# A change to a kernel

A Trainium2 kernel in raw Bass. Each change is traced through the code before it is run; then its result is given, and at the end why.

## The inputs

From the reference program:

~~~python
kernel_name = 'mk_macaron_d1_jaxref_r8_60652c'
_drawn_inputs = setup_inputs
def setup_inputs(seed: int=0):
    np.random.seed(seed)
    _w = jnp.asarray
    def _L0_attn_setup():
        import jax, jax.numpy as jnp
        import numpy as np
        B, S, D = (4, 256, 128)
        key = jax.random.key(seed)
        k1, k2, k3, k4 = jax.random.split(key, 4)
        x = jax.random.normal(k1, (B, S, D), dtype=jnp.float32)
        Qw = jax.random.normal(k2, (D, D), dtype=jnp.float32) / 40
        Kw = jax.random.normal(k3, (D, D), dtype=jnp.float32) / 40
        Vw = jax.random.normal(k4, (D, D), dtype=jnp.float32) / 40
        return {'x': x, 'Qw': Qw, 'Kw': Kw, 'Vw': Vw}
    _L0_attn_in = _L0_attn_setup()
    def _L0_ffn_setup():
        import jax, jax.numpy as jnp
        import numpy as np
        B, S, D, H, E = (2, 256, 128, 512, 8)
        key = jax.random.key(seed)
        k0, k1, k2, k3 = jax.random.split(key, 4)
        x = jax.random.normal(k0, (B, S, D), dtype=jnp.float32)
        router_w = jax.random.normal(k1, (E, D), dtype=jnp.float32) * 0.02
        w1 = jax.random.normal(k2, (E, D, H), dtype=jnp.float32) * 0.02
        w2 = jax.random.normal(k3, (E, H, D), dtype=jnp.float32) * 0.02
        return {'x': x, 'router_w': router_w, 'w1': w1, 'w2': w2}
    _L0_ffn_in = _L0_ffn_setup()
    _d = {'L0_attn_x': _L0_attn_in['x'], 'L0_attn_Qw': _L0_attn_in['Qw'], 'L0_attn_Kw': _L0_attn_in['Kw'], 'L0_attn_Vw': _L0_attn_in['Vw'], 'L0_ffn_router_w': _L0_ffn_in['router_w'], 'L0_ffn_w1': _L0_ffn_in['w1'], 'L0_ffn_w2': _L0_ffn_in['w2']}
    _x0 = _d['L0_attn_x']
    _d['L0_attn_x'] = jax.random.normal(jax.random.fold_in(jax.random.key(seed), 1), (4, 512, 128), dtype=_x0.dtype)
    del _x0
    return _d
def setup_inputs(seed=0):
    import zlib
    import numpy as np
    out = dict(_drawn_inputs(seed))
    spreads = {}
    factors = {'L0_attn_Qw': 8.0, 'L0_attn_Kw': 8.0}
    for name, (base, spread) in spreads.items():
        noise = np.random.default_rng([zlib.crc32(name.encode()), seed]).standard_normal(out[name].shape)
        drawn = base * np.exp(spread * noise) if base else spread * noise
        out[name] = jnp.asarray(drawn.astype(out[name].dtype))
    for name, factor in factors.items():
        out[name] = (out[name] * factor).astype(out[name].dtype)
    return out
~~~

## The kernel

This version passes the check below. Parts that the changes do not touch are left out, as marked.

~~~python
from contextlib import ExitStack
from itertools import chain
import concourse.bass as bass
from concourse import mybir
F32 = mybir.dt.float32
BF16 = mybir.dt.bfloat16
F16 = mybir.dt.float16
I32 = mybir.dt.int32
ALU = mybir.AluOpType
ACT = mybir.ActivationFunctionType
AX = mybir.AxisListType.X
P = 128
D = 128
H = 512
E = 8
TOP = 2
BATCH, SEQ = 4, 512
TILES = BATCH * SEQ // P
GROUPS = 2
GT = TILES // GROUPS
HALF = GT // 2
HC = H // P
MAX_BLOCKS = (GT * P * TOP + (P - 1) * E) // P
OFFSETS = 4
BLOCKS = GROUPS * MAX_BLOCKS
PACK = 4
PACK_SIZES = [1, 2] + [PACK] * 10 + [2, 1]
assert sum(PACK_SIZES[:7]) == MAX_BLOCKS and sum(PACK_SIZES) == BLOCKS
PACKS = len(PACK_SIZES)
GROUP_PACKS = PACKS // GROUPS
PACK_STARTS = [m * BLOCKS + sum(PACK_SIZES[:n]) for m in range(2) for n in range(PACKS)]
LAST_PACKS = 2 * PACKS - GROUP_PACKS
H_BANKS = 4
WIDE_BUFS = 8
PACK_BUFS = 3
FETCH_SEMS = 4
FILL_PARTS = 4
LN_EPS = 1e-5
TOPK_EPS = 1e-9
SCORE_SCALE = float(D) ** -0.5
MASKED = -3.0e38
RSQRT_MAGIC = float(0x5F3759DF)
NEWTON_STEPS = 3
def macaron(nc, x, q_w, k_w, v_w, router_w, w1, w2, out):
    with ExitStack() as ctx:
        def sb(name, shape, dt=F32):
            return ctx.enter_context(nc.sbuf_tensor(name, shape, dt))
        def sem(name):
            return ctx.enter_context(nc.semaphore(name))
        xn_rows = [nc.dram_tensor(f"xn_rows{g}", (GT * P, D), F32).ap() for g in range(GROUPS)]
        slots_out = [nc.dram_tensor(f"slots_out{g}", (MAX_BLOCKS * P, D), F32).ap() for g in range(GROUPS)]
        ROWS = TOP * GT * P
        final_rows = nc.dram_tensor("final_rows", (GROUPS * ROWS + MAX_BLOCKS * P, D), F32).ap()
        WIDE = D + 1
        slots_in = [nc.dram_tensor(f"slots_in{g}", (MAX_BLOCKS * P, WIDE), F32).ap() for g in range(GROUPS)]
        w1_sb, w2_sb = sb("w1_sb", [P, E * H]), sb("w2_sb", [P, E * H])
        qw, kw, vw = sb("qw", [P, D]), sb("kw", [P, D]), sb("vw", [P, D])
        qw_kw_T, qk_w = sb("qw_kw_T", [P, 2 * D]), sb("qk_w", [P, D])
        router_rows, router_T = sb("router_rows", [E, D]), sb("router_T", [P, E])
        ident, ident16 = sb("ident", [P, P]), sb("ident16", [P, P], BF16)
        before16 = sb("before16", [P, P], BF16)
        ones16 = sb("ones16", [P, P], BF16)
# ... lines 63 to 68 left out
        numbered = sb("numbered", [P, MAX_BLOCKS, WIDE])
        xs = sb("xs", [P, TILES, D])
        xn_numbered = [[sb(f"xn_numbered{g}{k}", [P, GT, WIDE]) for k in range(TOP)] for g in range(GROUPS)]
# ... lines 72 to 87 left out
        over = sb("over", [P, E, GT])
# ... lines 89 to 103 left out
        row_of = sb("row_of", [P, BLOCKS], I32)
# ... lines 105 to 109 left out
        QT = [sb(f"QT{h}", [P, SEQ]) for h in range(2)]
        V = [sb(f"V{h}", [P, HALF, D]) for h in range(2)]
# ... lines 112 to 115 left out
        bank = [ctx.enter_context(nc.psum_tensor(f"bank{k}", [P, 512], F32)) for k in range(8)]
        xT_ps, y_ps = bank[0], (bank[1], bank[4])
        h_ps = (bank[2], bank[3], bank[5], bank[6])
        def h_of(c):
            return h_ps[c % BLOCKS % H_BANKS]
# ... lines 121 to 125 left out
        UNIT_BANKS = 6
# ... lines 127 to 143 left out
        row_known, third_returned = sem("row_known"), sem("third_returned")
# ... lines 145 to 148 left out
        x_fetched = [sem(f"x_fetched{k}") for k in range(FETCH_SEMS)]
        x_loaded = [sem(f"x_loaded{k}") for k in range(PACK_BUFS)]
        y_stored = [sem(f"y_stored{k}") for k in range(PACK_BUFS)]
        xT_ready, xT_copied = sem("xT_ready"), sem("xT_copied")
        w1_copied = sem("w1_copied")
        h_ready, act_ready = sem("h_ready"), sem("act_ready")
        y_ready, y_copied = sem("y_ready"), sem("y_copied")
        def pair(name):
            return [sem(f"{name}{h}") for h in range(2)]
# ... lines 158 to 167 left out
        NORM_OF_ROUTE = [0, 1, 3, 5]
        NORM_OF_ATTEND = [2, 4]
        CENTRED = [NORM_OF_ROUTE[0], NORM_OF_ROUTE[2]]
        NORMS_IN_ORDER = [NORM_OF_ROUTE[1], NORM_OF_ATTEND[0], NORM_OF_ATTEND[1], NORM_OF_ROUTE[3]]
        NT_BANKS = {NORM_OF_ROUTE[0]: (0, 1), NORM_OF_ROUTE[1]: (5, 6), NORM_OF_ROUTE[2]: (6, 2),
                    NORM_OF_ROUTE[3]: (5, 6), NORM_OF_ATTEND[0]: (6, 3), NORM_OF_ATTEND[1]: (6, 3)}
        def nT_ps(n, h):
            return bank[NT_BANKS[n][h]]
        def unit_ps(i, h):
            return bank[(2 * i + h) % UNIT_BANKS]
        def group_of_norm(n):
            return NORM_OF_ROUTE.index(n) % GROUPS if n in NORM_OF_ROUTE else NORM_OF_ATTEND.index(n)
        TRANSPOSES_BESIDE = 1
        LOGITS_BESIDE = 4
        RANKS_BESIDE = 7
        SECOND_COPIES_BESIDE = 3, 5
        FIRST_TRANSPOSES_BESIDE = 0, 1
        COPIES_BESIDE = 0, 1
        FIRST_LOGITS_BESIDE = 4
        FIRST_RANKS_BESIDE = 9
        FIRST_ROWS_BESIDE = 15
        FIRST_FILL = 6
        TURN_W_BESIDE, QK_W_BESIDE = 19, 21
        FIRST_PIECES = (0, 1, 5, 6, 7, 10, 11, 12, 13, 14, 15, 16)
        FIRST_COMBINES = (36, 39, 42, 45)
        FIRST_NORM = 46
        RSTD_OF_ROWS = {0: 1, 2: 4}
        FIRST_RETURN = 11
        FIRST_RETURN_WAITS = (29, 33, 37, 41)
        FETCHED_AMID = ((11,), (12, 13), (), ())
        LAST_SCATTER_WAITS = {3: 12, 6: 15}
        RETURNED_AHEAD = 2
        RETURN_WAITS = {2: 18, 3: 20, 4: 22, 5: 25}
        THIRD_LOADED_BEFORE = 2 * PACKS - 1
        LAST_COMBINES = (37, 39, 41, 43)
        def blocks_of(n):
            return range(PACK_STARTS[n], PACK_STARTS[n] + PACK_SIZES[n % PACKS])
        def pack_of(c):
            return max(n for n in range(2 * PACKS) if PACK_STARTS[n] <= c)
        def group_of_pack(n):
            return n // GROUP_PACKS % GROUPS
        def rows_of_pack(n):
            first = PACK_STARTS[n] % MAX_BLOCKS
            return slice(first * P, (first + len(blocks_of(n))) * P)
        def transfers_until(n, first, sems):
            return sum(len(blocks_of(p)) for p in range(first, n + 1) if p % sems == n % sems)
        def packs_until(n, first):
            return len([p for p in range(first, n + 1) if p % PACK_BUFS == n % PACK_BUFS])
        def first_product_at(m):
            for n in range(m * PACKS, (m + 1) * PACKS):
                yield n, min(1, len(blocks_of(n)) - 1)
        def offset_reader(eng, regs, m):
            known = {}
            def at(c):
                b = c - m * BLOCKS
                if b % MAX_BLOCKS % OFFSETS == 0:
                    if b == MAX_BLOCKS:
                        eng.wait_ge(routed, GROUPS * (m + 1))
                    n = min(OFFSETS, MAX_BLOCKS - b % MAX_BLOCKS)
                    eng.load(regs[:n], expert_at[0:1, b:b + n])
                    for j in range(n):
                        known[c + j] = eng.snap(regs[j], min_val=0, max_val=(E - 1) * H)
                return known[c]
            return at
        @block.sync
        def _(sp):
# ... lines 234 to 250 left out
            def load(n):
                k, size = n % PACK_BUFS, len(blocks_of(n))
                if n >= PACKS + PACK_BUFS:
                    sp.wait_ge(row_known, n - PACKS - PACK_BUFS + 1)
                source = slots_in[group_of_pack(n)][rows_of_pack(n), :]
                sp.dma_start(xb_pack[k][:, 0:size, :], source.rearrange("(j p) d -> p j d", p=P)
                             ).then_inc(x_loaded[k], 16)
            def store(n):
                k, size = n % PACK_BUFS, len(blocks_of(n))
                sp.wait_ge(y_copied, n + 1)
                there = slots_out[group_of_pack(n)][rows_of_pack(n), :].rearrange("(j p) d -> p j d", p=P)
                sp.dma_start(there, yb_pack[k][:, 0:size, :]).then_inc(y_stored[k], 16)
            def fill_part(n):
                q, table = n % FILL_PARTS, slots_in[n // FILL_PARTS].rearrange("(p n) d -> p n d", p=P)
                if n == 0:
                    sp.wait_ge(numbered_set, TOP * GROUPS + 2)
                first, end = q * MAX_BLOCKS // FILL_PARTS, (q + 1) * MAX_BLOCKS // FILL_PARTS
                sp.dma_start(table[:, first:end, :], numbered[:, first:end, :]).then_inc(slots_numbered, 16)
            def load_final(g):
                tiles = final_rows[g * ROWS:(g + 1) * ROWS, :].rearrange("(p n) d -> p (n d)", p=P)
                for q in range(GT // 2):
                    part = slice(2 * q * TOP * D, 2 * (q + 1) * TOP * D)
                    sp.dma_start(y_rows[g][:, 2 * q:2 * q + 2].rearrange("p t k d -> p (t k d)"),
                                 tiles[:, part]).then_inc(final_loaded[g][q], 16)
            for n in range(PACKS):
                store(n)
                if FIRST_FILL <= n < FIRST_FILL + FILL_PARTS:
                    fill_part(2 * (n - FIRST_FILL))
                    fill_part(2 * (n - FIRST_FILL) + 1)
            sp.wait_ge(scattered[0], 16 * TOP * GT)
            load(PACKS)
            load(PACKS + 1)
            for n in range(PACKS + 2, 2 * PACKS):
                if n == LAST_PACKS:
                    sp.wait_ge(scattered[1], 16 * TOP * GT)
                if n == THIRD_LOADED_BEFORE:
                    sp.wait_ge(third_returned, 16 * MAX_BLOCKS)
# ... lines 288 to 290 left out
            def store_out(t):
                sp.wait_ge(combined, TILES + t + 2)
                sp.dma_start(o_tiles[:, t:t + 2, :], xs[:, t:t + 2, :]).then_inc(out_stored, 16)
            for t in range(0, GT, 2):
                store_out(t)
            for n in range(2 * PACKS - PACK_BUFS, 2 * PACKS):
                sp.wait_ge(final_stored[n % PACK_BUFS], 16 * transfers_until(n, LAST_PACKS, PACK_BUFS))
            load_final(1)
            for t in range(GT, TILES, 2):
# ... lines 300 to 302 left out
        def _(pool):
# ... lines 304 to 309 left out
            pool.affine_select(out=ident[:], in_=ident[:], compare_op=ALU.not_equal, fill=1.0, base=0,
                               pattern=[[-1, P]], channel_multiplier=1).then_inc(ident_set, 1)
            pool.wait_ge(consts, 4)
            pool.affine_select(out=ident16[:], in_=ident16[:], compare_op=ALU.not_equal, fill=1.0, base=0,
                               pattern=[[-1, P]], channel_multiplier=1).then_inc(consts, 1)
            pool.affine_select(out=before16[:], in_=before16[:], compare_op=ALU.is_gt, fill=0.0, base=0,
                               pattern=[[1, P]], channel_multiplier=-1).then_inc(consts, 1)
            pool.affine_select(out=causal16[:], in_=causal16[:], compare_op=ALU.is_ge, fill=MASKED, base=0,
                               pattern=[[-1, P]], channel_multiplier=1).then_inc(consts, 1)
            pool.iota(rev_e[:], [[-1, E]], base=E, channel_multiplier=0,
                      allow_small_or_imprecise_dtypes=True).then_inc(consts, 1)
            pool.iota(block_floor[:], [[0, E], [P, GT]], base=0, channel_multiplier=0,
                      allow_small_or_imprecise_dtypes=True).then_inc(consts, 1)
            pool.iota(any_block_no[:], [[1, MAX_BLOCKS]], base=0, channel_multiplier=0,
                      allow_small_or_imprecise_dtypes=True).then_inc(consts, 1)
            pool.iota(col_no[:], [[1, P]], base=0, channel_multiplier=0,
                      allow_small_or_imprecise_dtypes=True).then_inc(consts, 1)
            pool.iota(token_row[:], [[0, TOP], [1, GT]], base=0, channel_multiplier=GT,
                      allow_small_or_imprecise_dtypes=True).then_inc(consts, 1)
            pool.iota(block_no[:], [[1, MAX_BLOCKS], [0, E - 1]], base=0, channel_multiplier=0,
                      allow_small_or_imprecise_dtypes=True).then_inc(consts, 1)
            for g in range(GROUPS):
                for k in range(TOP):
                    pool.iota(xn_numbered[g][k][:, :, D], [[TOP, GT]], base=g * ROWS + k, channel_multiplier=TOP * GT,
                              allow_small_or_imprecise_dtypes=True).then_inc(numbered_set, 1)
            pool.iota(numbered[:, :, D], [[1, MAX_BLOCKS]], base=GROUPS * ROWS, channel_multiplier=MAX_BLOCKS,
                      allow_small_or_imprecise_dtypes=True).then_inc(numbered_set, 1)
            def normalise_rows(r):
                g = r % GROUPS
                if r == 2:
                    pool.wait_ge(xn_stored[0], 16)
                pool.wait_ge(rstd_ready, RSTD_OF_ROWS[r])
                for t in range(GT):
                    n = g * GT + t
                    pool.tensor_scalar(xn[g][:, t, :], xs[:, n, :], moments[:, n, 0:1], rstd[:, n:n + 1],
                                       ALU.subtract, ALU.mult).then_inc(xn_ready, 1)
            def gather_in(n):
                g = group_of_pack(n)
                if n in (0, GROUP_PACKS):
                    pool.wait_ge(xn_stored[g], 16)
                    pool.wait_ge(rows_known, g + 1)
                if n > 2:
                    pool.wait_ge(xT_ready, n - 1)
                for c in blocks_of(n):
                    b = c % MAX_BLOCKS
                    pool.indirect_dma_start(
                        xb_first[:, b, :], None, xn_rows[g],
                        bass.IndirectOffsetOnAxis(ap=row_in[g][:, b:b + 1], axis=0)).then_inc(x_fetched[n % FETCH_SEMS], 16)
            def scatter(r):
                g = r % GROUPS
                pool.wait_ge(slotted, r + 1)
                for t in range(GT):
                    if r == 3 and t in LAST_SCATTER_WAITS:
                        pool.wait_ge(h_ready, BLOCKS + LAST_SCATTER_WAITS[t])
                    for k in range(TOP):
                        pool.indirect_dma_start(
                            slots_in[g], bass.IndirectOffsetOnAxis(ap=slot_of[g][:, k, t:t + 1], axis=0),
                            xn_numbered[g][k][:, t, :], None).then_inc(scattered[g], 16)
            def gather(p):
                g = p % GROUPS
                end = (p + 1) * GROUP_PACKS
                for n in range(end - PACK_BUFS, end):
                    pool.wait_ge(y_stored[n % PACK_BUFS], 16 * packs_until(n, 0))
                for t in range(GT):
                    for k in range(TOP):
                        pool.indirect_dma_start(
                            y_rows[g][:, t, k, :], None, slots_out[g],
                            bass.IndirectOffsetOnAxis(ap=slot_of[g][:, k, t:t + 1], axis=0)
                        ).then_inc(gathered[g][t], 16)
                        yield
            def store_final(n):
                pool.wait_ge(row_known, n - PACKS + 1)
                pool.wait_ge(y_copied, n + 1)
                for j, c in enumerate(blocks_of(n)):
                    b = c - BLOCKS
                    rows, stored = ((y_third[:, b, :], third_returned) if n < LAST_PACKS else
                                    (yb_pack[n % PACK_BUFS][:, j, :], final_stored[n % PACK_BUFS]))
                    pool.indirect_dma_start(
                        final_rows, bass.IndirectOffsetOnAxis(ap=row_of[:, b:b + 1], axis=0),
                        rows, None).then_inc(stored, 16)
            def some_of(transfers, count):
                for _ in range(count):
                    next(transfers, None)
            normalise_rows(0)
            for n in range(FIRST_RETURN):
                gather_in(n)
            returning = gather(0)
            for i in range(GT // 2):
                pool.wait_ge(h_ready, FIRST_RETURN_WAITS[i])
                some_of(returning, TOP * GT // 4)
                for n in FETCHED_AMID[i]:
                    gather_in(n)
            for _ in chain(returning, gather(1)):
                pass
            normalise_rows(2)
            pool.wait_ge(xn_ready, 2 * GT)
            pool.wait_ge(slots_numbered, 16 * 2 * FILL_PARTS)
            pool.wait_ge(second_copied[0], 2)
            scatter(2)
            for n in range(PACKS, PACKS + RETURNED_AHEAD):
                store_final(n)
            pool.wait_ge(second_copied[1], 2)
            scatter(3)
            for n in range(PACKS + RETURNED_AHEAD, 2 * PACKS):
                if n - PACKS in RETURN_WAITS:
                    pool.wait_ge(h_ready, BLOCKS + RETURN_WAITS[n - PACKS])
                store_final(n)
        @block.scalar
        def _(sc):
            def copy_nT(n, h):
                g, idx = group_of_norm(n), 2 * n + h
                sc.wait_ge(nT_written, idx + 1)
                nc.scalar.copy(nT[g][:, h, :], nT_ps(n, h)[:]).then_inc(nT_copied, 1)
            def centre(r, h):
                sc.wait_ge(neg_mean_ready, r + h + 1)
                if r:
                    sc.wait_ge(nT_written, h + 1)
                for t in range(HALF):
                    n = (r % GROUPS) * GT + h * HALF + t
                    nc.scalar.activation(centred[h][:, t, :], xs[:, n, :], ACT.Identity,
                                         bias=neg_mean[:, n:n + 1]).then_inc(centred_ready, 1)
            def exp_logits(r):
                sc.wait_ge(shifted_ready, r + 1)
                nc.scalar.activation(expd[:], shifted[:], ACT.Exp).then_inc(expd_ready, 1)
            offset_regs = [sc.alloc_register(f"offset_act{n}") for n in range(OFFSETS)]
            def expert_phase(m, beside):
                end = (m + 1) * BLOCKS
                sc.wait_ge(routed, GROUPS * m + 1)
                offset = offset_reader(sc, offset_regs, m)
                def copy_w1(c):
                    if c >= WIDE_BUFS:
                        sc.wait_ge(h_ready, c - WIDE_BUFS + 1)
                    nc.scalar.copy(w1_block[c % WIDE_BUFS][:], w1_sb[:, bass.ds(offset(c), H)]).then_inc(w1_copied, 1)
                def gelu(c):
                    sc.wait_ge(h_ready, c + 1)
                    if c >= WIDE_BUFS:
                        sc.wait_ge(y_ready, pack_of(c - WIDE_BUFS) + 1)
                    nc.scalar.activation(act[c % WIDE_BUFS][:], h_of(c)[:], ACT.Gelu).then_inc(act_ready, 1)
                first = m * BLOCKS
                copy_w1(first)
                copy_w1(first + 1)
                beside(0)
                beside(1)
                copy_w1(first + 2)
                copy_w1(first + 3)
                for c in range(first, end):
                    gelu(c)
                    if c + H_BANKS < end:
                        copy_w1(c + H_BANKS)
                    beside(c - first + 2)
            def project(a):
                for h in range(2):
                    sc.wait_ge(q_written[h], a + 1)
                    nc.scalar.copy(QT[h][:], q_ps[h][:]).then_inc(q_copied[h], 1)
            def attend(a):
                def soften(i, h):
                    n, t, w = HALF * a + i, GT * a + HALF * h + i, (i + 1) * P
                    sc.wait_ge(bias_ready[h], n + 1)
                    if n >= 2:
                        sc.wait_ge(pT_written[h], n - 1)
                    nc.scalar.activation(probs[h][n % 2][:, 0:w], unit_ps(i, h)[:, 0:w], ACT.Exp,
                                         bias=neg_max[:, t:t + 1],
                                         accum_out=row_sum[:, t:t + 1]).then_inc(exped[h], 1)
                def copy_pT(i, h):
                    n, w = HALF * a + i, (i + 1) * P
                    sc.wait_ge(pT_written[h], n + 1)
                    if n:
                        sc.wait_ge(o_written[h], n)
                    nc.scalar.copy(probs_T[h][:, 0:w], unit_ps(i, h)[:, 0:w]).then_inc(pT_copied[h], 1)
                units = [(i, h) for i in range(HALF) for h in range(2)]
                soften(*units[0])
                soften(*units[1])
                for u in range(GT):
                    if u + 2 < GT:
                        soften(*units[u + 2])
                    copy_pT(*units[u])
            def copy_for_second_pick(g, h):
                tiles = slice(h * HALF, (h + 1) * HALF)
                nc.scalar.copy(xn_numbered[g][1][:, tiles, 0:D], xn[g][:, tiles, :]).then_inc(second_copied[g], 1)
            def copy_both(n):
                copy_nT(n, 0)
                copy_nT(n, 1)
# ... lines 492 to 502 left out
            def copy_beside(s):
                if s in COPIES_BESIDE:
                    copy_nT(NORM_OF_ROUTE[1], COPIES_BESIDE.index(s))
# ... lines 506 to 520 left out
            def route_last(s):
                if s == TRANSPOSES_BESIDE:
                    copy_nT(NORM_OF_ROUTE[3], 0)
                if s == TRANSPOSES_BESIDE + 1:
                    copy_nT(NORM_OF_ROUTE[3], 1)
                if s in SECOND_COPIES_BESIDE:
                    copy_for_second_pick(1, SECOND_COPIES_BESIDE.index(s))
# ... lines 528 to 530 left out
        def _(dve):
# ... lines 532 to 536 left out
            def then(ins):
                ins.then_inc(dve_step, 1)
                steps[0] += 1
                dve.wait_ge(dve_step, steps[0])
                return ins
            def aggregate():
                if unaggregated:
                    t, count = unaggregated.pop()
                    dve.wait_ge(counted, count)
                    return v.bn_aggr(moments[:, t, :], stats[t // GT][:, t % GT, :])
            def tile_stats(t):
                v.bn_stats(stats[t // GT][:, t % GT, :], xs[:, t, :]).then_inc(counted, 1)
                counts[0] += 1
                aggregate()
                unaggregated.append((t, counts[0]))
            ln_work = var_eps, half_bits, rstd, newton
            def mean_of(r, h):
                pending = aggregate()
                if pending:
                    then(pending)
                first = (r % GROUPS) * GT + h * HALF
                v.tensor_scalar(neg_mean[:, first:first + HALF], moments[:, first:first + HALF, 0], -1.0, None,
                                ALU.mult).then_inc(neg_mean_ready, 1)
            def rstd_of(first, n):
                pending = aggregate()
                if pending:
                    then(pending)
                var_eps, half_bits, rstd, newton = (a[:, first:first + n] for a in ln_work)
                then(v.tensor_scalar(var_eps, moments[:, first:first + n, 1], LN_EPS, None, ALU.add))
                then(v.tensor_scalar(half_bits, var_eps.bitcast(I32), 1, None, ALU.logical_shift_right))
                then(v.tensor_scalar(rstd.bitcast(I32), half_bits, -1.0, RSQRT_MAGIC, ALU.mult, ALU.add))
                yield
                for k in range(NEWTON_STEPS):
                    if k == 2:
                        yield
                    then(v.tensor_tensor(newton, rstd, rstd, ALU.mult))
                    then(v.scalar_tensor_tensor(newton, newton, -0.5, var_eps, ALU.mult, ALU.mult))
                    better = v.scalar_tensor_tensor(rstd, newton, 1.5, rstd, ALU.add, ALU.mult)
                    if k < NEWTON_STEPS - 1:
                        then(better)
                better.then_inc(rstd_ready, 1)
                rstds[0] += 1
                dve.wait_ge(rstd_ready, rstds[0])
                yield
            def normalise(n):
                g = group_of_norm(n)
                there = xn[g] if n in NORM_OF_ROUTE else xa[g]
                if n == NORM_OF_ROUTE[3]:
                    dve.wait_ge(xn_stored[1], 16)
                for t in range(GT):
                    if t == HALF:
                        yield
                    v.tensor_scalar(there[:, t, :], xs[:, g * GT + t, :], moments[:, g * GT + t, 0:1],
                                    rstd[:, g * GT + t:g * GT + t + 1],
                                    ALU.subtract, ALU.mult).then_inc(normed, 1)
                dve.wait_ge(normed, (NORMS_IN_ORDER.index(n) + 1) * GT)
                yield
            def per_tile(a):
                return a.unsqueeze(2).to_broadcast([P, GT, E])
            def pick_top(scores, chosen):
                then(v.tensor_tensor(key[:], scores[:], per_tile(top[:]), ALU.is_equal))
                then(v.tensor_tensor(key[:], key[:], rev_e[:].unsqueeze(1).to_broadcast([P, GT, E]), ALU.mult))
                then(v.tensor_reduce(best[:], key[:], AX, ALU.max))
                then(v.tensor_tensor(chosen[:], key[:], per_tile(best[:]), ALU.is_equal))
            def route(r):
                g = r % GROUPS
                dve.wait_ge(logits_ready, r + 1)
# ... lines 604 to 660 left out
                if r < GROUPS:
                    dve.wait_ge(rows_written, r + 1)
                    v.tensor_copy(row_in[g][:], row_ps).then_inc(rows_known, 1)
                    yield
            def gates(r):
                g = r % GROUPS
                dve.wait_ge(expd_ready, r + 1)
                then(v.tensor_reduce(den[:], expd[:], AX, ALU.add))
                then(v.reciprocal(prob1[:], den[:]))
                then(v.tensor_tensor(work[:], expd[:], pick2[:], ALU.mult))
                then(v.tensor_reduce(prob2[:], work[:], AX, ALU.add))
                yield
                then(v.tensor_tensor(prob2[:], prob2[:], prob1[:], ALU.mult))
                then(v.scalar_tensor_tensor(den[:], prob1[:], TOPK_EPS, prob2[:], ALU.add, ALU.add))
                then(v.reciprocal(den[:], den[:]))
                then(v.scalar_tensor_tensor(gate[g][:, 0, :], prob1[:], 0.5, den[:], ALU.mult, ALU.mult))
                then(v.scalar_tensor_tensor(gate[g][:, 1, :], prob2[:], 0.5, den[:], ALU.mult, ALU.mult))
                yield
            def rest(pieces):
                for _ in pieces:
                    pass
            def expert_phase(m, beside):
                first = m * BLOCKS
                def copy_xT(n):
                    columns = slice(0, len(blocks_of(n)) * P)
                    dve.wait_ge(xT_ready, n + 1)
                    if n >= 2:
                        dve.wait_ge(h_ready, PACK_STARTS[n - 1])
                    v.tensor_copy(xT_pack[n % 2][:, columns], xT_ps[:, columns]).then_inc(xT_copied, 1)
                    if m:
                        b, size, rows = PACK_STARTS[n] - BLOCKS, len(blocks_of(n)), xb_pack[n % PACK_BUFS]
                        v.tensor_copy(row_of[:, b:b + size], rows[:, 0:size, D]).then_inc(row_known, 1)
                def copy_y(n):
                    size = len(blocks_of(n))
                    here = yb_pack[n % PACK_BUFS][:, 0:size, :]
                    dve.wait_ge(y_ready, n + 1)
                    if n >= LAST_PACKS + PACK_BUFS:
                        dve.wait_ge(final_stored[n % PACK_BUFS],
                                    16 * transfers_until(n - PACK_BUFS, LAST_PACKS, PACK_BUFS))
                    elif n >= LAST_PACKS:
                        dve.wait_ge(y_stored[n % PACK_BUFS], 16 * packs_until(n - PACKS // PACK_BUFS * PACK_BUFS, 0))
                    elif n >= PACKS:
                        b = PACK_STARTS[n] - BLOCKS
                        here = y_third[:, b:b + size, :]
                    elif n >= PACK_BUFS:
                        dve.wait_ge(y_stored[n % PACK_BUFS], 16 * packs_until(n - PACK_BUFS, 0))
                    v.tensor_copy(here.rearrange("p j d -> p (j d)"),
                                  y_ps[n % 2][:, 0:size * D]).then_inc(y_copied, 1)
                copy_xT(m * PACKS)
                beside(0)
                beside(1)
                for n, turn_at in first_product_at(m):
                    for j, c in enumerate(blocks_of(n)):
                        beside(c - first + 2)
                        if j == turn_at and n + 1 < (m + 1) * PACKS:
                            copy_xT(n + 1)
                    if n > m * PACKS:
                        copy_y(n - 1)
                copy_y((m + 1) * PACKS - 1)
            def combine(p, tiles):
                g = p % GROUPS
                for k in range(TOP):
                    for n, t in enumerate(tiles):
                        tile = xs[:, g * GT + t, :]
                        if k:
                            dve.wait_ge(dve_step, steps[0] - len(tiles) + n + 1)
                        elif p >= GROUPS:
                            dve.wait_ge(final_loaded[g][t // 2], 16)
                        else:
                            dve.wait_ge(gathered[g][t], 16 * TOP)
                        add = v.scalar_tensor_tensor(tile, y_rows[g][:, t, k, :], gate[g][:, k, t:t + 1], tile,
                                                     ALU.mult, ALU.add)
                        add.then_inc(combined if k else dve_step, 1)
                    if not k:
                        steps[0] += len(tiles)
            def combine_and_count(p, tiles):
                combine(p, tiles)
                for t in tiles:
                    dve.wait_ge(combined, p * GT + t + 1)
                    tile_stats(p * GT + t)
            def pair_of(q):
                return range(2 * q, 2 * q + 2)
            def copy_values(a):
                for h in range(2):
                    dve.wait_ge(v_written[h], a + 1)
                    v.tensor_copy(V[h][:].rearrange("p t d -> p (t d)"), v_ps[h][:]).then_inc(v_copied[h], 1)
            def turned_weights():
                dve.wait_ge(w_turned, 1)
                v.tensor_copy(qw_kw_T[:], qw_kw_T_ps).then_inc(w_T_copied, 1)
            def scaled_product():
                dve.wait_ge(qk_w_written, 1)
                v.tensor_scalar(qk_w[:], qk_w_ps, SCORE_SCALE, None, ALU.mult).then_inc(qk_w_copied, 1)
            def attend(a, beside):
                def maxima(i, h):
                    n, t, w = HALF * a + i, GT * a + HALF * h + i, (i + 1) * P
                    dve.wait_ge(scored[h], n + 1)
                    v.reduce_max(neg_max[:, t:t + 1], unit_ps(i, h)[:, 0:w], AX, negate=True).then_inc(bias_ready[h], 1)
                def finish(i, h):
                    n, t = HALF * a + i, GT * a + HALF * h + i
                    dve.wait_ge(exped[h], n + 1)
                    then(v.reciprocal(row_inv[:, t:t + 1], row_sum[:, t:t + 1]))
                    dve.wait_ge(o_written[h], n + 1)
                    v.scalar_tensor_tensor(xs[:, t, :], unit_ps(i, h)[:, 0:D], row_inv[:, t:t + 1],
                                           xs[:, t, :], ALU.mult, ALU.add).then_inc(attended[h], 1)
                    beside(2 * i + h)
                    dve.wait_ge(attended[h], n + 1)
                    tile_stats(t)
                units = [(i, h) for i in range(HALF) for h in range(2)]
                for u in range(3):
                    maxima(*units[u])
                for u in range(GT):
                    if u + 3 < GT:
                        maxima(*units[u + 3])
                    finish(*units[u])
# ... lines 775 to 791 left out
            def beside_first(s):
                if s in FIRST_PIECES:
                    next(pieces)
                if s == TURN_W_BESIDE + 1:
                    turned_weights()
                if s == QK_W_BESIDE + 1:
                    scaled_product()
                if s in FIRST_COMBINES:
                    combine_and_count(0, pair_of(FIRST_COMBINES.index(s)))
                if s >= FIRST_NORM:
                    next(norm_pieces, None)
            expert_phase(0, beside_first)
            rest(pieces)
            rest(norm_pieces)
            rest(gates(1))
            copy_values(0)
            attend(0, lambda u: combine_and_count(1, pair_of(u // 2 - 2)) if u in (4, 6) else None)
            for h in range(2):
                mean_of(2, h)
            for q in range(2, 4):
                combine_and_count(1, pair_of(q))
            rest(rstd_of(0, TILES))
            rest(normalise(NORM_OF_ATTEND[1]))
            pieces = route(2)
            for _ in range(3):
                next(pieces)
            copy_values(1)
            rest(pieces)
            attend(1, lambda u: None)
            pieces = chain(rstd_of(GT, GT), normalise(NORM_OF_ROUTE[3]), gates(2), iter([None]), route(3))
            for _ in range(4):
                next(pieces)
            def beside_last(s):
                if s < MAX_BLOCKS:
                    next(pieces, None)
                if s in LAST_COMBINES:
                    combine(2, pair_of(LAST_COMBINES.index(s)))
            expert_phase(1, beside_last)
            rest(gates(3))
            for q in range(GT // 2):
                combine(3, pair_of(q))
        @block.tensor
        def _(pe):
            offset_regs = [pe.alloc_register(f"offset_pe{n}") for n in range(OFFSETS)]
# ... lines 836 to 852 left out
            def transpose_both(n):
                transpose_normed(n, 0)
                transpose_normed(n, 1)
            def logits(r):
                g, n = r % GROUPS, NORM_OF_ROUTE[r]
                if r:
                    pe.wait_ge(routed, r)
                    pe.wait_ge(rows_known, min(r, GROUPS))
                for h in range(2):
                    pe.wait_ge(nT_copied, 2 * n + h + 1)
                    for t in range(HALF):
                        c = (h * HALF + t) * E
                        mm = nc.tensor.matmul(logit_ps[:, c:c + E], nT[g][:, h, t * P:(t + 1) * P], router_T[:],
                                              start=True, stop=True)
                mm.then_inc(logits_ready, 1)
            def ranks(r):
                pe.wait_ge(picked_ready, r + 1)
                flat = picked16[:].rearrange("p t e -> p (t e)")
                nc.tensor.matmul(rank_ps, before16[:], flat, start=True, stop=True, skip_group_check=True)
                for k in range(1, GT):
                    nc.tensor.matmul(rank_ps[:, k * E:GT * E], ones16[:], flat[:, 0:(GT - k) * E],
                                     start=False, stop=True, skip_group_check=True)
                for t in range(GT):
                    mm = nc.tensor.matmul(count_ps, ones16[:], picked16[:, t, :], start=(t == 0), stop=(t == GT - 1))
                mm.then_inc(ranked, 1)
            def rows(g):
                pe.wait_ge(one_hots, TOP * (g + 1))
                for j in range(TOP * GT):
                    mm = nc.tensor.matmul(row_ps, at_row16[:, j, :], block_rows16[:, j, :],
                                          start=(j == 0), stop=(j == TOP * GT - 1))
                mm.then_inc(rows_written, 1)
            def expert_phase(m, norm_beside, beside):
                first, last_pack = m * BLOCKS, (m + 1) * PACKS - 1
                offset = offset_reader(pe, offset_regs, m)
                def turn(n):
                    if m:
                        pe.wait_ge(x_loaded[n % PACK_BUFS], 16 * packs_until(n, PACKS))
                    else:
                        pe.wait_ge(x_fetched[n % FETCH_SEMS], 16 * transfers_until(n, 0, FETCH_SEMS))
                    if n:
                        pe.wait_ge(xT_copied, n)
                    for j, c in enumerate(blocks_of(n)):
                        tokens = xb_pack[n % PACK_BUFS][:, j, 0:D] if m else xb_first[:, c % MAX_BLOCKS, :]
                        mm = nc.tensor.transpose(xT_ps[:, j * P:(j + 1) * P], tokens, ident[:])
                    mm.then_inc(xT_ready, 1)
                def first_product(n, j):
                    c = PACK_STARTS[n] + j
                    pe.wait_ge(xT_copied, n + 1)
                    pe.wait_ge(w1_copied, c + 1)
                    if c >= H_BANKS:
                        pe.wait_ge(act_ready, c - H_BANKS + 1)
                    if c - first in (2, 3):
                        pe.wait_ge(nT_copied, 2 * norm_beside + c - first - 1)
                    for q in range(HC):
                        mm = nc.tensor.matmul(h_of(c)[:, q * P:(q + 1) * P],
                                              w1_block[c % WIDE_BUFS][:, q * P:(q + 1) * P],
                                              xT_pack[n % 2][:, j * P:(j + 1) * P], start=True, stop=True)
                    mm.then_inc(h_ready, 1)
                def second_product(n, j):
                    c = PACK_STARTS[n] + j
                    at = offset(c)
                    pe.wait_ge(act_ready, c + 1)
                    if j == 0 and n >= 2:
                        pe.wait_ge(y_copied, n - 1)
                    for q in range(HC):
                        mm = nc.tensor.matmul(y_ps[n % 2][:, j * D:(j + 1) * D],
                                              act[c % WIDE_BUFS][:, q * P:(q + 1) * P],
                                              w2_sb[:, bass.ds(at + q * D, D)], start=(q == 0), stop=(q == HC - 1),
                                              skip_group_check=True)
                    if c + 1 == PACK_STARTS[n] + len(blocks_of(n)):
                        mm.then_inc(y_ready, 1)
                pe.wait_ge(routed, GROUPS * m + 1)
                turn(m * PACKS)
                beside(0)
                beside(1)
                for n, turn_at in first_product_at(m):
                    behind = len(blocks_of(n - 1)) if n > m * PACKS else 0
                    for j in range(max(len(blocks_of(n)), behind)):
                        if j < len(blocks_of(n)):
                            first_product(n, j)
                        if j == turn_at and n < last_pack:
                            turn(n + 1)
                        if j < behind:
                            second_product(n - 1, j)
                        if j < len(blocks_of(n)):
                            beside(PACK_STARTS[n] + j - first + 2)
                for j in range(len(blocks_of(last_pack))):
                    second_product(last_pack, j)
            def turn_weights():
                pe.wait_ge(attn_w_in, 48)
                pe.wait_ge(rows_known, GROUPS)
                nc.tensor.transpose(qw_kw_T_ps[:, 0:D], qw[:], ident[:])
                nc.tensor.transpose(qw_kw_T_ps[:, D:2 * D], kw[:], ident[:]).then_inc(w_turned, 1)
            def multiply_weights():
                pe.wait_ge(w_T_copied, 1)
                nc.tensor.matmul(qk_w_ps, qw_kw_T[:, 0:D], qw_kw_T[:, D:2 * D], start=True,
                                 stop=True).then_inc(qk_w_written, 1)
            def project(a):
                for h in range(2):
                    pe.wait_ge(nT_copied, 2 * NORM_OF_ATTEND[a] + h + 1)
                    nc.tensor.matmul(q_ps[h][:], qk_w[:], nT[a][:, h, :], start=True, stop=True).then_inc(q_written[h], 1)
                for h in range(2):
                    for t in range(HALF):
                        mm = nc.tensor.matmul(v_ps[h][:, t * D:(t + 1) * D], nT[a][:, h, t * P:(t + 1) * P], vw[:],
                                              start=True, stop=True)
                    mm.then_inc(v_written[h], 1)
            def attend(a):
                def score(i, h):
                    n, w, u = HALF * a + i, (i + 1) * P, 2 * i + h
                    pe.wait_ge(q_copied[h], a + 1)
                    if u in (2, 3):
                        pe.wait_ge(v_copied[h], a + 1)
                    if u >= UNIT_BANKS:
                        pe.wait_ge(attended[h], n - 2)
                    here = unit_ps(i, h)
                    nc.tensor.matmul(here[:, 0:w], QT[h][:, i * P:w], nT[a][:, h, 0:w], start=True, stop=True,
                                     skip_group_check=True)
                    nc.tensor.matmul(here[:, i * P:w], ident16[:], causal16[:], start=False, stop=True,
                                     skip_group_check=True).then_inc(scored[h], 1)
                def transpose_probs(i, h):
                    n = HALF * a + i
                    pe.wait_ge(exped[h], n + 1)
                    for j in range(i + 1):
                        mm = nc.tensor.transpose(unit_ps(i, h)[:, j * P:(j + 1) * P],
                                                 probs[h][n % 2][:, j * P:(j + 1) * P], ident[:])
                    mm.then_inc(pT_written[h], 1)
                def mix(i, h):
                    n = HALF * a + i
                    pe.wait_ge(pT_copied[h], n + 1)
                    if not i:
                        pe.wait_ge(v_copied[h], a + 1)
                    for j in range(i + 1):
                        mm = nc.tensor.matmul(unit_ps(i, h)[:, 0:D], probs_T[h][:, j * P:(j + 1) * P], V[h][:, j, :],
                                              start=(j == 0), stop=(j == i))
                    mm.then_inc(o_written[h], 1)
                units = [(i, h) for i in range(HALF) for h in range(2)]
                for u in range(3):
                    score(*units[u])
                transpose_probs(*units[0])
                for u in range(GT):
                    if u + 3 < GT:
                        score(*units[u + 3])
                    if u + 1 < GT:
                        transpose_probs(*units[u + 1])
                    mix(*units[u])
# ... lines 998 to 1007 left out
            def route_second(s):
# ... lines 1009 to 1018 left out
                if s == QK_W_BESIDE:
                    multiply_weights()
            expert_phase(0, NORM_OF_ROUTE[1], route_second)
            pe.wait_ge(y_copied, PACKS)
            pe.wait_ge(qk_w_copied, 1)
            transpose_both(NORM_OF_ATTEND[0])
            project(0)
            attend(0)
            for h in range(2):
                pe.wait_ge(attended[h], HALF)
            transpose_both(NORM_OF_ROUTE[2])
            logits(2)
            transpose_both(NORM_OF_ATTEND[1])
            project(1)
            ranks(2)
            attend(1)
            for h in range(2):
                pe.wait_ge(attended[h], 2 * HALF)
            def route_last(s):
                if s == TRANSPOSES_BESIDE:
                    transpose_normed(NORM_OF_ROUTE[3], 0)
                if s == TRANSPOSES_BESIDE + 1:
                    transpose_normed(NORM_OF_ROUTE[3], 1)
                if s == LOGITS_BESIDE:
                    logits(3)
                if s == RANKS_BESIDE:
                    ranks(3)
            expert_phase(1, NORM_OF_ROUTE[3], route_last)
_INS = ['L0_attn_x', 'L0_attn_Qw', 'L0_attn_Kw', 'L0_attn_Vw', 'L0_ffn_router_w', 'L0_ffn_w1', 'L0_ffn_w2']
def kernel(**inputs):
# ... lines 1049 to 1054 left out
    for name in _INS:
        a = _np.ascontiguousarray(inputs[name])
        arrays[f"in_{name}"] = a
        args.append(nc.dram_tensor(f"in_{name}", a.shape, _mybir.dt.from_np(a.dtype), kind="ExternalInput").ap())
    out = nc.dram_tensor("out", inputs['L0_attn_x'].shape, _mybir.dt.float32, kind="ExternalOutput").ap()
# ... lines 1060 to 1063 left out
~~~

## The check

Each version is built for the chip and then run in the instruction-level simulator with its race detector on. The run must end, and the outputs must be finite and agree with the reference within bounds. A version can fail by a data race, a semaphore race, a deadlock, NaN or inf, wrong values, a read of memory that it has not written, or a refusal by the build. The simulator fills memory that was never written with NaN and refuses most reads of bytes that still belong to an earlier tile. The race detector takes semaphore waits and drains, with what follows from them, as order. Queue order serves between TensorE's matmuls and transposes, except in the row-tile case below; on another engine it does not order a compute instruction's write after an earlier compute instruction's read, whatever the distance. It also counts as data races, when nothing orders them, two engines on one PSUM bank and 32-partition quadrant, reads included; two matmuls from different row tiles of one tiling mode into one bank and quadrant; and two Pool instructions in which different Q7 cores both read or both write the same 16 partitions, the cores being counted from each operand's start partition. A wait on an engine's compute instruction covers its earlier compute instructions. Most reads of SBUF or PSUM bytes last written under another tensor's name are refused, padding included.

## Change 1, to the kernel above

~~~diff
--- before.py
+++ after.py
@@ -50,7 +50,7 @@
         xn_rows = [nc.dram_tensor(f"xn_rows{g}", (GT * P, D), F32).ap() for g in range(GROUPS)]
         slots_out = [nc.dram_tensor(f"slots_out{g}", (MAX_BLOCKS * P, D), F32).ap() for g in range(GROUPS)]
         ROWS = TOP * GT * P
-        final_rows = nc.dram_tensor("final_rows", (GROUPS * ROWS + MAX_BLOCKS * P, D), F32).ap()
+        final_rows = [nc.dram_tensor(f"final_rows{g}", (ROWS + MAX_BLOCKS * P, D), F32).ap() for g in range(GROUPS)]
         WIDE = D + 1
         slots_in = [nc.dram_tensor(f"slots_in{g}", (MAX_BLOCKS * P, WIDE), F32).ap() for g in range(GROUPS)]
         w1_sb, w2_sb = sb("w1_sb", [P, E * H]), sb("w2_sb", [P, E * H])
@@ -178,8 +178,9 @@
         def group_of_norm(n):
             return NORM_OF_ROUTE.index(n) % GROUPS if n in NORM_OF_ROUTE else NORM_OF_ATTEND.index(n)
         TRANSPOSES_BESIDE = 1
-        LOGITS_BESIDE = 4
-        RANKS_BESIDE = 7
+        LOGITS_BESIDE = 3
+        RANKS_BESIDE = 5
+        LAST_PIECES = {0: 1, 3: 1, 4: 2, 5: 1, 6: 1, 7: 1}
         SECOND_COPIES_BESIDE = 3, 5
         FIRST_TRANSPOSES_BESIDE = 0, 1
         COPIES_BESIDE = 0, 1
@@ -192,11 +193,10 @@
         FIRST_COMBINES = (36, 39, 42, 45)
         FIRST_NORM = 46
         RSTD_OF_ROWS = {0: 1, 2: 4}
-        FIRST_RETURN = 11
-        FIRST_RETURN_WAITS = (29, 33, 37, 41)
-        FETCHED_AMID = ((11,), (12, 13), (), ())
+        FETCH_WAITS = {3: 1, 4: 3, 5: 6, 6: 8, 8: 15, 9: 18, 10: 20, 11: 23, 12: 26}
+        FIRST_RETURN_WAITS = (31, 34, 36)
         LAST_SCATTER_WAITS = {3: 12, 6: 15}
-        RETURNED_AHEAD = 2
+        RETURNED_AHEAD = 0
         RETURN_WAITS = {2: 18, 3: 20, 4: 22, 5: 25}
         THIRD_LOADED_BEFORE = 2 * PACKS - 1
         LAST_COMBINES = (37, 39, 41, 43)
@@ -267,7 +267,7 @@
                 first, end = q * MAX_BLOCKS // FILL_PARTS, (q + 1) * MAX_BLOCKS // FILL_PARTS
                 sp.dma_start(table[:, first:end, :], numbered[:, first:end, :]).then_inc(slots_numbered, 16)
             def load_final(g):
-                tiles = final_rows[g * ROWS:(g + 1) * ROWS, :].rearrange("(p n) d -> p (n d)", p=P)
+                tiles = final_rows[g][0:ROWS, :].rearrange("(p n) d -> p (n d)", p=P)
                 for q in range(GT // 2):
                     part = slice(2 * q * TOP * D, 2 * (q + 1) * TOP * D)
                     sp.dma_start(y_rows[g][:, 2 * q:2 * q + 2].rearrange("p t k d -> p (t k d)"),
@@ -330,9 +330,9 @@
                       allow_small_or_imprecise_dtypes=True).then_inc(consts, 1)
             for g in range(GROUPS):
                 for k in range(TOP):
-                    pool.iota(xn_numbered[g][k][:, :, D], [[TOP, GT]], base=g * ROWS + k, channel_multiplier=TOP * GT,
+                    pool.iota(xn_numbered[g][k][:, :, D], [[TOP, GT]], base=k, channel_multiplier=TOP * GT,
                               allow_small_or_imprecise_dtypes=True).then_inc(numbered_set, 1)
-            pool.iota(numbered[:, :, D], [[1, MAX_BLOCKS]], base=GROUPS * ROWS, channel_multiplier=MAX_BLOCKS,
+            pool.iota(numbered[:, :, D], [[1, MAX_BLOCKS]], base=ROWS, channel_multiplier=MAX_BLOCKS,
                       allow_small_or_imprecise_dtypes=True).then_inc(numbered_set, 1)
             def normalise_rows(r):
                 g = r % GROUPS
@@ -348,8 +348,12 @@
                 if n in (0, GROUP_PACKS):
                     pool.wait_ge(xn_stored[g], 16)
                     pool.wait_ge(rows_known, g + 1)
-                if n > 2:
-                    pool.wait_ge(xT_ready, n - 1)
+                if g:
+                    pool.wait_ge(xT_ready, pack_of(blocks_of(n)[-1] - MAX_BLOCKS) + 1)
+                if n >= FETCH_SEMS:
+                    pool.wait_ge(x_fetched[n % FETCH_SEMS], 16 * transfers_until(n - FETCH_SEMS, 0, FETCH_SEMS))
+                if n in FETCH_WAITS:
+                    pool.wait_ge(h_ready, FETCH_WAITS[n])
                 for c in blocks_of(n):
                     b = c % MAX_BLOCKS
                     pool.indirect_dma_start(
@@ -385,20 +389,19 @@
                     rows, stored = ((y_third[:, b, :], third_returned) if n < LAST_PACKS else
                                     (yb_pack[n % PACK_BUFS][:, j, :], final_stored[n % PACK_BUFS]))
                     pool.indirect_dma_start(
-                        final_rows, bass.IndirectOffsetOnAxis(ap=row_of[:, b:b + 1], axis=0),
+                        final_rows[group_of_pack(n)], bass.IndirectOffsetOnAxis(ap=row_of[:, b:b + 1], axis=0),
                         rows, None).then_inc(stored, 16)
             def some_of(transfers, count):
                 for _ in range(count):
                     next(transfers, None)
             normalise_rows(0)
-            for n in range(FIRST_RETURN):
+            for n in range(PACKS):
                 gather_in(n)
             returning = gather(0)
             for i in range(GT // 2):
-                pool.wait_ge(h_ready, FIRST_RETURN_WAITS[i])
+                if i:
+                    pool.wait_ge(h_ready, FIRST_RETURN_WAITS[i - 1])
                 some_of(returning, TOP * GT // 4)
-                for n in FETCHED_AMID[i]:
-                    gather_in(n)
             for _ in chain(returning, gather(1)):
                 pass
             normalise_rows(2)
@@ -813,17 +816,18 @@
             rest(rstd_of(0, TILES))
             rest(normalise(NORM_OF_ATTEND[1]))
             pieces = route(2)
-            for _ in range(3):
+            for _ in range(5):
                 next(pieces)
             copy_values(1)
             rest(pieces)
-            attend(1, lambda u: None)
-            pieces = chain(rstd_of(GT, GT), normalise(NORM_OF_ROUTE[3]), gates(2), iter([None]), route(3))
+            pieces = gates(2)
+            attend(1, lambda u: next(pieces, None))
+            pieces = chain(rstd_of(GT, GT), normalise(NORM_OF_ROUTE[3]), route(3))
             for _ in range(4):
                 next(pieces)
             def beside_last(s):
-                if s < MAX_BLOCKS:
-                    next(pieces, None)
+                for _ in range(LAST_PIECES.get(s, 0)):
+                    next(pieces)
                 if s in LAST_COMBINES:
                     combine(2, pair_of(LAST_COMBINES.index(s)))
             expert_phase(1, beside_last)
@@ -947,10 +951,11 @@
                 pe.wait_ge(w_T_copied, 1)
                 nc.tensor.matmul(qk_w_ps, qw_kw_T[:, 0:D], qw_kw_T[:, D:2 * D], start=True,
                                  stop=True).then_inc(qk_w_written, 1)
-            def project(a):
+            def project(a, between=lambda: None):
                 for h in range(2):
                     pe.wait_ge(nT_copied, 2 * NORM_OF_ATTEND[a] + h + 1)
                     nc.tensor.matmul(q_ps[h][:], qk_w[:], nT[a][:, h, :], start=True, stop=True).then_inc(q_written[h], 1)
+                between()
                 for h in range(2):
                     for t in range(HALF):
                         mm = nc.tensor.matmul(v_ps[h][:, t * D:(t + 1) * D], nT[a][:, h, t * P:(t + 1) * P], vw[:],
@@ -1029,8 +1034,7 @@
             transpose_both(NORM_OF_ROUTE[2])
             logits(2)
             transpose_both(NORM_OF_ATTEND[1])
-            project(1)
-            ranks(2)
+            project(1, between=lambda: ranks(2))
             attend(1)
             for h in range(2):
                 pe.wait_ge(attended[h], 2 * HALF)
~~~

### Trace

**Step 1, the hunks in order.**
- `final_rows` becomes two DRAM tensors of ROWS + MAX_BLOCKS*P rows.
- `LOGITS_BESIDE` 4→3, `RANKS_BESIDE` 7→5, and a new `LAST_PIECES`.
- `FETCH_WAITS` replaces `FIRST_RETURN` and `FETCHED_AMID`. The return waits become (31, 34, 36), and `RETURNED_AHEAD` becomes 0.
- `load_final`, the two iotas and `store_final` use per-group numbering.
- `gather_in` drops `xT_ready >= n-1` and gains waits on `xT_ready` (group 1), `x_fetched` and `h_ready`.
- Pool fetches all 14 packs before returning rows.
- DVE: `route(2)` runs five pieces before `copy_values(1)`, `gates(2)` moves into `attend(1)`, and `beside_last` follows `LAST_PIECES`.
- PE: `ranks(2)` moves between the q and v products.

**Step 2, numbers.** GT=8, MAX_BLOCKS=3064//128=23, BLOCKS=46, PACKS=14, ROWS=2048. First-phase packs start at 0,1,3,7,11,15,19,23,27,31,35,39,43,45.

**Step 3, can an index leave the split tensors?** A real row is k+16p+2t, at most 1+2032+14=2047. A filler row is 2048+b+23p, at most 2048+22+2921=4991, and each tensor has 4992 rows. Both `slots_in` tables get the same filler numbers, but packs 14..20 go to `final_rows[0]` and 21..27 to `final_rows[1]` by `n // GROUP_PACKS % GROUPS`. `load_final` reads 16 rows per partition, row 16p+2t+k, which matches the iota. All values are exact in fp32, and `[0:ROWS, :]` is fully covered by the real slots.

**Step 4, xb_first reuse: can group 1 overwrite a block not yet transposed?** Pack 7 writes b 0..3; `pack_of(26-23)`=pack_of(3)=2, so it waits `xT_ready >= 3`. Pack 8 (b 4..7) waits 4, pack 9 waits 5, pack 10 waits 6, and packs 11, 12 and 13 wait 7. The increment sits on each pack's last transpose, and a wait covers earlier PE work. Group 0 packs are first writes, so they need no such wait.

**Step 5, can one fetch's increments meet another's wait?** Four semaphores serve 14 packs. Pack 4 waits `x_fetched[0] >= 16*1`, pack 8 waits 16*(1+4), and pack 12 waits 16*(1+4+4). No two packs on one semaphore are in flight together, which is the Trainium skill's DMA rule of one semaphore per in-flight slot. The PE wait for pack n can then be met only by packs up to n.

**Step 6, do FETCH_WAITS deadlock?** PE runs `turn(n+1)` after product j=min(1,len-1).
- Pack 3 needs h_ready 1, which is block 0 and needs turn 0.
- Pack 4 needs 3 (block 2), before turn 2. Pack 5 needs 6 (block 5), after turn 3, already issued. Pack 6 needs 8 (block 7 in pack 3).
- Pack 7 needs `rows_known >= 2`. Those pieces fall at s=15,16 (blocks 13,14), which need turn 5, issued.
- Pack 8 needs 15 (block 14): turn 5. Pack 9 needs 18 (block 17): turn 6. Pack 10 needs 20: turn 6. Pack 11 needs 23 (block 22): turn 7. Pack 12 needs 26 (block 25): turn 8.
Every needed fetch is issued first, so this closes.

**Step 7, returns against the combines.** `gather(0)` waits for stores of packs 4..6, available while pack 7 runs. The first four transfers are tiles 0,1 and precede the return loop's h_ready waits; DVE wants them at s=36. Tiles 2,3 (s=39, block 37) need h_ready 31. Tiles 4,5 (s=42) need 34. Tiles 6,7 (s=45, block 43) need 36, block 35 in pack 10, whose `copy_xT(10)` DVE issued at block 32. No cycle appears.

**Step 8, RETURNED_AHEAD = 0.** All `store_final` calls follow `scatter(3)`, which waits `h_ready` up to 46+15, block 14 of phase two, needing turn 19. `load(19)` waits only `row_known >= 3`. DVE copies packs 14..20 into `y_third` with no wait on Pool. `load(21)` waits `scattered[1]`, which comes before any store. The later wait of 46+25 needs turn 22, reachable by then. `load(27)` waits `third_returned`, satisfied by packs 14..20. So the chain moves forward.

**Step 9, ranks(2) between the products.** PE waits `picked_ready >= 3`, from `route(2)`, whose logits PE already issued. Could v writes collide with DVE reading ranks? The `v_ps` and `rank_ps` bank assignments are left out. The waits `u in (2, 3)` on `v_copied` suggest v lies in units 2,3 (banks 2,3), and units use banks 0..5 only, away from the small outputs; this is an inference. The v products stand behind `ranks(2)` on PE, whose picks DVE gives within the five pieces, so `copy_values(1)` after them cannot block.

**Step 10, gates(2) inside attend(1).** `finish` calls `beside(2*i+h)`, so u=0..7 gives eight nexts; `gates` has two yields and is exhausted by the third. Its `gate[0]` writes follow `combine(0)`, whose instructions were waited on through `combined`. `then` keeps `dve_step` exact. It finishes before `route(3)` overwrites `pick2`. It does wait `expd_ready >= 3`. If ACT ran `exp_logits(2)` after its `attend(1)`, the two would wait on each other; that ACT line is left out.

**Step 11, LAST_PIECES.** Nexts: 4+(1+1+2+1+1+1)=11. `rstd_of` yields 3 and `normalise` 2, leaving six for `route(3)`, with no `rest(pieces)` afterwards. Too few yields would raise at build; too many would lose the tail. The `route` body is left out. Its old timing, three pieces before ranks, fits 3+3, and the printed lines contradict nothing.

**Step 12, DVE and PE in the last phase.** At s=3 (block 47) DVE awaits logits; PE reaches `beside(3)` after `first_product(15,0)` and `second_product(14,0)`, with xT 15 copied already. `logits(3)` waits `nT_copied` 12, which ACT copies at its s=2 after `gelu(46)`. At s=4 two pieces finish the picks, then `copy_xT(16)` lets PE do block 49 and reach `ranks(3)` at s=5. DVE copied y of pack 14 before waiting there. `expert_at` columns below 23 are the only ones loaded then.

**Step 13, weighing.** No printed line yields a race or cycle. The riskiest new access is the group 1 fetch into `xb_first`, closed by `pool.wait_ge(xT_ready, pack_of(blocks_of(n)[-1] - MAX_BLOCKS) + 1)`. What remains is the unseen position of `exp_logits(2)` (deadlock) and the yield count of `route`. A pass is forecast.

Verdict before the run: it passes the check (chance of passing: 77 in 100).

### Result

The version passed the check. It also gave the right result on a Trainium2 chip.

## Why change 1 passed

A near version failed with a data race:

~~~text
RaceCondition: Single-core race (core 0)
WRITE(final_rows) without proper synchronization with prior op WRITE(final_rows) that updates third_returned to 32, but this WRITE only waited on third_returned >= 0. Both are SDMA packets (numbered per (queue, engine) ring, over the whole run, in the order their producers registered them): prior is packet #111 on SWDGE queue 0 (qPoolDynamic) engine 13; current is packet #134 on SWDGE queue 0 (qPoolDynamic) engine 13: same ring (engine 13), but no packet from #111 up to (not including) #134 carries DMB or WB, and a bit on the later packet itself orders nothing before it. Remedy: DMB or WB on t [cut]
[cut]
~~~

From that version to this one:

~~~diff
--- before.py
+++ after.py
@@ -51,5 +51,5 @@
         slots_out = [nc.dram_tensor(f"slots_out{g}", (MAX_BLOCKS * P, D), F32).ap() for g in range(GROUPS)]
         ROWS = TOP * GT * P
-        final_rows = nc.dram_tensor("final_rows", (GROUPS * ROWS + MAX_BLOCKS * P, D), F32).ap()
+        final_rows = [nc.dram_tensor(f"final_rows{g}", (ROWS + MAX_BLOCKS * P, D), F32).ap() for g in range(GROUPS)]
         WIDE = D + 1
         slots_in = [nc.dram_tensor(f"slots_in{g}", (MAX_BLOCKS * P, WIDE), F32).ap() for g in range(GROUPS)]
@@ -268,5 +268,5 @@
                 sp.dma_start(table[:, first:end, :], numbered[:, first:end, :]).then_inc(slots_numbered, 16)
             def load_final(g):
-                tiles = final_rows[g * ROWS:(g + 1) * ROWS, :].rearrange("(p n) d -> p (n d)", p=P)
+                tiles = final_rows[g][0:ROWS, :].rearrange("(p n) d -> p (n d)", p=P)
                 for q in range(GT // 2):
                     part = slice(2 * q * TOP * D, 2 * (q + 1) * TOP * D)
@@ -331,7 +331,7 @@
             for g in range(GROUPS):
                 for k in range(TOP):
-                    pool.iota(xn_numbered[g][k][:, :, D], [[TOP, GT]], base=g * ROWS + k, channel_multiplier=TOP * GT,
+                    pool.iota(xn_numbered[g][k][:, :, D], [[TOP, GT]], base=k, channel_multiplier=TOP * GT,
                               allow_small_or_imprecise_dtypes=True).then_inc(numbered_set, 1)
-            pool.iota(numbered[:, :, D], [[1, MAX_BLOCKS]], base=GROUPS * ROWS, channel_multiplier=MAX_BLOCKS,
+            pool.iota(numbered[:, :, D], [[1, MAX_BLOCKS]], base=ROWS, channel_multiplier=MAX_BLOCKS,
                       allow_small_or_imprecise_dtypes=True).then_inc(numbered_set, 1)
             def normalise_rows(r):
@@ -390,5 +390,5 @@
                                     (yb_pack[n % PACK_BUFS][:, j, :], final_stored[n % PACK_BUFS]))
                     pool.indirect_dma_start(
-                        final_rows, bass.IndirectOffsetOnAxis(ap=row_of[:, b:b + 1], axis=0),
+                        final_rows[group_of_pack(n)], bass.IndirectOffsetOnAxis(ap=row_of[:, b:b + 1], axis=0),
                         rows, None).then_inc(stored, 16)
             def some_of(transfers, count):
~~~

The easiest place to break is `store_final`. `RETURNED_AHEAD = 0` puts every one of its scatters after `scatter(3)`, so `scattered[1]` no longer covers any of them.

An unused slot s of either group carries its table's base plus s. In the near version both groups wrote one `final_rows` with base `GROUPS * ROWS`, so a slot unused in both groups named the same row twice.

The message fits. `third_returned` reaching 32 is the second group 0 transfer, block 1. Packets #111 and #134 lie 23 apart, which is `MAX_BLOCKS`; if each transfer is one packet per ring, the later one is likely group 1's block 1, in pack 21. That write waited on `third_returned >= 0`. The message and the DMA page agree that one ring does not order two writes.

`final_rows[group_of_pack(n)]` gives each group its own filler rows. Within a group, rows are distinct: 0..2047 real and 2048..4991 filler.

The starting kernel shared the rows too. Its `RETURNED_AHEAD = 2` sent blocks 0 to 2 before `scatter(3)`. SP's wait on `scattered[1]` before `load(21)` then covered them, by the page's strongly ordered semaphore writes. For blocks 3 to 7, which group 1 stores in packs 21 and 22, no printed wait does this; the drawn routing probably leaves no common filler there (not run).

The trace in hindsight. The forecast was right. Step 3 decided it: same filler numbers, separate tensors, highest row 4991. It stopped at bounds and never named the collision of two writes. Step 8 treated `RETURNED_AHEAD = 0` only as a deadlock question, and step 13 put the chief risk in `xb_first`.

Step 8 is false at "The later wait of 46+25 needs turn 22". That count is block 24 of the phase, in pack 21 at j=1. `first_product` is issued there before `turn(22)`, so turn 21 suffices.

Steps 9, 10 and 11 rested on left-out lines: the bank assignments, the place of `exp_logits(2)`, and `route`'s yields with a guessed 3+3. The result settles these for this run: no bank race, deadlock or short generator.

To carry over. When scatters from two groups share a table and unused entries carry filler row numbers, check whether both groups can name the same filler row. If a change moves such scatters past another transfer, find which wait had ordered the two groups' writes.
